# A change to a kernel

A Trainium2 kernel in Tile. Each change is traced through the code before it is run; then its result is given, and at the end why.

## The inputs

From the reference program:

~~~python
kernel_name = 'mk_seq_preln_d1_jaxref_r4_43890f'
_drawn_inputs = setup_inputs
def setup_inputs(seed: int=0):
    np.random.seed(seed)
    _w = jnp.asarray
    def _L0_attn_setup():
        import jax, jax.numpy as jnp
        import numpy as np
        HEADS = 32
        key = jax.random.key(seed)
        ks = jax.random.split(key, 5)
        H = 1024
        B, S = (2, 512)
        w_scale = 1.0 / np.sqrt(H)
        return {'x': jax.random.normal(ks[0], (B, S, H), dtype=jnp.float32), 'attn_qkvw': jax.random.normal(ks[1], (H, 3 * H), dtype=jnp.float32) * w_scale, 'attn_qkvb': jax.random.normal(ks[2], (3 * H,), dtype=jnp.float32) * 0.02, 'attn_ow': jax.random.normal(ks[3], (H, H), dtype=jnp.float32) * w_scale, 'attn_ob': jax.random.normal(ks[4], (H,), dtype=jnp.float32) * 0.02}
    _L0_attn_in = _L0_attn_setup()
    def _L0_ffn_setup():
        import jax, jax.numpy as jnp
        import numpy as np
        D = 1024
        F = 2752
        B, S = (4, 512)
        key = jax.random.key(seed)
        k_x, k_g, k_u, k_d = jax.random.split(key, 4)
        scale = 0.02
        return {'x': jax.random.normal(k_x, (B, S, D), dtype=jnp.float32), 'W_gate': jax.random.normal(k_g, (F, D), dtype=jnp.float32) * scale, 'W_up': jax.random.normal(k_u, (F, D), dtype=jnp.float32) * scale, 'W_down': jax.random.normal(k_d, (D, F), dtype=jnp.float32) * scale}
    _L0_ffn_in = _L0_ffn_setup()
    _d = {'L0_attn_x': _L0_attn_in['x'], 'L0_attn_attn_qkvw': _L0_attn_in['attn_qkvw'], 'L0_attn_attn_qkvb': _L0_attn_in['attn_qkvb'], 'L0_attn_attn_ow': _L0_attn_in['attn_ow'], 'L0_attn_attn_ob': _L0_attn_in['attn_ob'], 'L0_ffn_W_gate': _L0_ffn_in['W_gate'], 'L0_ffn_W_up': _L0_ffn_in['W_up'], 'L0_ffn_W_down': _L0_ffn_in['W_down']}
    _x0 = _d['L0_attn_x']
    _d['L0_attn_x'] = jax.random.normal(jax.random.fold_in(jax.random.key(seed), 1), (2, 1024, 1024), dtype=_x0.dtype)
    del _x0
    return _d
def setup_inputs(seed=0):
    import zlib
    import numpy as np
    out = dict(_drawn_inputs(seed))
    spreads = {}
    factors = {'L0_attn_attn_qkvb': 2.756, 'L0_attn_attn_ob': 2.815}
    for name, (base, spread) in spreads.items():
        noise = np.random.default_rng([zlib.crc32(name.encode()), seed]).standard_normal(out[name].shape)
        drawn = base * np.exp(spread * noise) if base else spread * noise
        out[name] = jnp.asarray(drawn.astype(out[name].dtype))
    for name, factor in factors.items():
        out[name] = (out[name] * factor).astype(out[name].dtype)
    return out
~~~

## The kernel

This version passes the check below. Lines that stand in the diff are not repeated here, as marked.

~~~python
import math
from contextlib import ExitStack
import concourse.bass as bass
import concourse.tile as tile
from concourse import mybir
from concourse._compat import with_exitstack
from concourse.masks import make_identity
F32 = mybir.dt.float32
F32R = mybir.dt.float32r
AF = mybir.ActivationFunctionType
ALU = mybir.AluOpType
AX = mybir.AxisListType
P = 128
HEADS = 32
HD = 32
NH = 512
EPS = 1e-5
PART = 4
DRAM = bass.MemoryType.DRAM
class Steps:
    def __init__(self):
# ... lines 22 to 49 stand in the diff
    tc: tile.TileContext,
    x: bass.AP,
    w_qk: bass.AP,
    w_v: bass.AP,
    b_qk: bass.AP,
    b_v: bass.AP,
    w_o: bass.AP,
    b_o: bass.AP,
    w_gu: bass.AP,
    w_gu_tail: bass.AP,
    w_dn: bass.AP,
    out: bass.AP,
):
    nc = tc.nc
    B, S, H = x.shape
    G = w_qk.shape[0]
# ... lines 66 to 71 stand in the diff
    FT = F - NFULL * P
    assert 2 * FT == P
# ... lines 74 to 80 stand in the diff
    dram = ctx.enter_context(tc.tile_pool(name="dram", bufs=1, space=DRAM))
    psum = ctx.enter_context(tc.tile_pool(name="psum", bufs=1, space=bass.MemoryType.PSUM))
    def ltile(shape, tag, bufs, name, dt=F32):
        return lin.tile(shape, dt, tag=tag, bufs=bufs, name=name)
    def T(name):
# ... lines 86 to 97 stand in the diff
        return const.tile(shape, F32, tag=tag, bufs=bufs, name=name)
    ident = const.tile([P, P], F32, tag="ident", name="ident")
    make_identity(nc, ident)
# ... lines 101 to 128 stand in the diff
        sd = small([P, 1], "sd", 3, f"sd_{name}")
# ... lines 130 to 151 stand in the diff
            nc.sync.dma_start(tiles[t], x[b, t * P : (t + 1) * P, :])
        def norm(t):
# ... lines 154 to 176 stand in the diff
            ps = st[w, s]
            nc.tensor.matmul(
                ps, wqk[b, g][:, w, kc, :], xnT[b, s][:, kc, :], start=(kc == 0), stop=(kc == KC - 1)
            )
            if kc < KC - 1:
                return
            bias = bqk_t[:, w * G + g : w * G + g + 1]
            full = Sm(f"qf_{b}_{g}_{w}_{s}")
            if w == 0:
                nc.vector.tensor_scalar(full, ps, bias, SCALE, ALU.add, ALU.mult)
            else:
                nc.scalar.activation(full, ps, AF.Identity, bias=bias, scale=1.0)
            hi = Sm(f"hi_{b}_{g}_{w}_{s}", F32R)
# ... lines 190 to 199 stand in the diff
                    last = w == 1 and s == NS - 1 and kc == KC - 1
# ... lines 201 to 221 stand in the diff
            nc.tensor.matmul(
                st["ps"],
                xnT[b, t // TB][:, kc, (t % TB) * P : (t % TB + 1) * P],
                st["w"][kc // 4][:, kc % 4, :],
                start=(kc == 0),
                stop=(kc == KC - 1),
            )
            if kc < KC - 1:
# ... lines 230 to 246 stand in the diff
            nc.gpsimd.memset(t[:, kt, :, 1, :], 1.0)
# ... lines 248 to 286 stand in the diff
                nc.tensor.matmul(
                    ps[:, s * NH : (s + 1) * NH],
                    self.q[i][:, qt * P : (qt + 1) * P],
                    self.k[i][:, s * NH : (s + 1) * NH],
                    start=True,
                    stop=True,
                )
            c = i * NT + qt
            nc.vector.tensor_reduce(self.nm[:, c : c + 1], ps, AX.X, ALU.max, negate=True)
        def spread(self):
# ... lines 297 to 309 stand in the diff
                nc.tensor.matmul(
                    ps[:, s * NH : (s + 1) * NH],
                    self.k[i][:, kt * P : (kt + 1) * P],
                    self.q[i][:, s * NH : (s + 1) * NH],
# ... lines 314 to 361 stand in the diff
            nxt = pairs[k + 1] if k + 1 < len(pairs) else None
            rows = []
# ... lines 364 to 478 stand in the diff
            if kc == 0:
                st["ps", which] = lps(f"pg_{b}_{blk}_{c}_{which}")
            ps = st["ps", which]
            nc.tensor.matmul(
                ps, w[:, which, kc, :], st["xT"][:, kc, :], start=(kc == 0), stop=(kc == KC - 1)
            )
            if kc < KC - 1:
                return
            if which == 0:
                sg = Sm(f"sg_{b}_{blk}_{c}")
                if tail:
                    nc.scalar.activation(sg[FT:], ps[:FT], AF.Silu)
# ... lines 491 to 516 stand in the diff
            if ci == 0:
                st["pd"] = lps(f"pd_{b}_{blk}_{pi}_{hf}_{t}")
            r = slice(FT, P) if c == NFULL else slice(0, P)
# ... lines 520 to 539 stand in the diff
        for c in chunks:
            if c % PART == 0:
                q.add(lambda pi=c // PART: alloc_h(pi))
# ... lines 543 to 602 stand in the diff
    from concourse.bass_utils import run_bass_kernel_spmd
    x = np.ascontiguousarray(inputs["L0_attn_x"])
    qkvw = np.asarray(inputs["L0_attn_attn_qkvw"])
    qkvb = np.asarray(inputs["L0_attn_attn_qkvb"])
    ow = np.asarray(inputs["L0_attn_attn_ow"])
    ob = np.ascontiguousarray(inputs["L0_attn_attn_ob"])
    wg = np.asarray(inputs["L0_ffn_W_gate"])
    wu = np.asarray(inputs["L0_ffn_W_up"])
    wd = np.asarray(inputs["L0_ffn_W_down"])
    H = x.shape[-1]
    F = wg.shape[0]
    G = KC = H // P
    NF = F // P
    gu = np.stack([wg, wu])
    arrays = {
        "in_x": x,
        "in_w_qk": np.ascontiguousarray(
            qkvw[:, : 2 * H].reshape(KC, P, 2, G, P).transpose(3, 1, 2, 0, 4)
        ),
        "in_w_v": np.ascontiguousarray(
            qkvw[:, 2 * H :].reshape(KC, P, H).transpose(1, 0, 2)
        ),
        "in_b_qk": np.ascontiguousarray(qkvb[: 2 * H].reshape(2 * G, P).T),
        "in_b_v": np.ascontiguousarray(qkvb[2 * H :]),
        "in_w_o": np.ascontiguousarray(ow.reshape(KC, P, H).transpose(1, 0, 2)),
        "in_b_o": ob,
        "in_w_gu": np.ascontiguousarray(
            gu[:, : NF * P].reshape(2, NF, P, KC, P).transpose(1, 4, 0, 3, 2)
        ),
        "in_w_gu_tail": np.ascontiguousarray(
            gu[:, NF * P :].reshape(2, F - NF * P, KC, P).transpose(3, 2, 0, 1)
        ).reshape(P, KC, 2 * (F - NF * P)),
        "in_w_dn": np.ascontiguousarray(wd.T),
    }
    nc = bacc.Bacc("TRN2", target_bir_lowering=False, num_devices=1, dynamic_dma_scratch_size=1024)
    args = [
        nc.dram_tensor(name, a.shape, mybir.dt.from_np(a.dtype), kind="ExternalInput").ap()
        for name, a in arrays.items()
    ]
    args.append(nc.dram_tensor("out_0", x.shape, F32, kind="ExternalOutput").ap())
    with tile.TileContext(nc) as tc:
        preln_block_kernel(tc, *args)
    r = run_bass_kernel_spmd(nc, [arrays], core_ids=[0])
    return r.results[0]["out_0"]
~~~

## The check

Each version is built for the chip and then run in the instruction-level simulator with its race detector on. The run must end, and the outputs must be finite and agree with the reference within bounds. A version can fail by a data race, a semaphore race, a deadlock, NaN or inf, wrong values, a read of memory that it has not written, or a refusal by the build. The simulator fills memory that was never written with NaN and refuses most reads of bytes that still belong to an earlier tile. Tile gives a tile its slot at its first write; tiles of one tag take their slots in the order in which the code first writes them, while other ready work may be reordered; a deadlock over slots is found when the kernel is built.

## Change 1, to the kernel above

~~~diff
--- before.py
+++ after.py
@@ -22,28 +22,59 @@
         self.items = []
     def add(self, fn, cost=0.0, needs=None, gives=None):
         self.items.append((fn, cost, needs, gives))
+    def slack(self, cost):
+        self.items.append((lambda: None, cost, None, None))
     @property
     def cost(self):
         return sum(i[1] for i in self.items)
-def interleave(done, *queues):
-    at = [0] * len(queues)
-    spent = [0.0] * len(queues)
-    total = [max(q.cost, 1e-9) for q in queues]
-    while True:
-        left = [i for i, q in enumerate(queues) if at[i] < len(q.items)]
-        if not left:
-            return
-        for i in sorted(left, key=lambda i: spent[i] / total[i]):
-            fn, cost, needs, gives = queues[i].items[at[i]]
-            if needs is None or needs in done:
-                fn()
-                at[i] += 1
-                spent[i] += cost
-                if gives is not None:
-                    done.add(gives)
-                break
-        else:
-            raise RuntimeError("the steps wait for each other")
+class Emitter:
+    def __init__(self):
+        self.done = set()
+        self.clock = 0.0
+        self.put_off = []
+    def later(self, delay, fn, gives=None):
+        self.put_off.append((self.clock + delay, len(self.put_off), fn, gives))
+    def settle(self, everything=False):
+        while True:
+            due = [p for p in self.put_off if p is not None and (everything or p[0] <= self.clock)]
+            if not due:
+                return
+            first = min(due, key=lambda p: p[:2])
+            self.put_off[self.put_off.index(first)] = None
+            first[2]()
+            if first[3] is not None:
+                self.done.add(first[3])
+    def run(self, *queues, side=()):
+        spent = {id(q): 0.0 for q in (*side, *queues)}
+        total = {id(q): max(q.cost, 1e-9) for q in (*side, *queues)}
+        while any(q.items for q in queues):
+            left = [q for q in (*side, *queues) if q.items]
+            for q in sorted(left, key=lambda q: spent[id(q)] / total[id(q)]):
+                fn, cost, needs, gives = q.items[0]
+                if needs is None or needs in self.done:
+                    q.items.pop(0)
+                    fn()
+                    spent[id(q)] += cost
+                    self.clock += cost
+                    if gives is not None:
+                        self.done.add(gives)
+                    self.settle()
+                    break
+            else:
+                waiting = [p for p in self.put_off if p is not None]
+                assert waiting, ("the steps wait for each other", [q.items[0][2] for q in left])
+                self.clock = min(p[0] for p in waiting)
+                self.settle()
+class Stream:
+    def __init__(self, bufs):
+        self.bufs, self.loads, self.at = bufs, [], 0
+    def next(self):
+        if self.at < len(self.loads):
+            self.at += 1
+            self.loads[self.at - 1]()
+    def begin(self):
+        for _ in range(self.bufs):
+            self.next()
 @with_exitstack
 def preln_block_kernel(
     ctx: ExitStack,
@@ -66,6 +97,7 @@
     KC = H // P
     NT = S // P
     NS = S // NH
+    NHF = H // NH
     TB = NH // P
     NFULL = w_gu.shape[0]
     F = w_dn.shape[0]
@@ -74,7 +106,8 @@
     HPG = P // HD
     PAIRS = HEADS // 2
     SCALE = 1.0 / math.sqrt(HD)
-    MM4, MM1 = 853.0, 213.0
+    MM4, MM1 = 855.0, 230.0
+    QTR = 4
     const = ctx.enter_context(tc.tile_pool(name="const", bufs=1))
     lin = ctx.enter_context(tc.tile_pool(name="lin", bufs=1))
     att = ctx.enter_context(tc.tile_pool(name="att", bufs=1))
@@ -86,12 +119,16 @@
         return ltile([P, KC, NH], "T", 2, name)
     def D(name):
         return ltile([P, 4, NH], "D", 3, name)
+    def Hs(name):
+        return ltile([P, 4, NH], "H", 2, name)
     def W(name):
         return ltile([P, 2, KC, P], "W", 2, name)
     def X(name):
         return ltile([P, H], "X", 6, name)
     def Sm(name, dt=F32):
         return ltile([P, NH], "S" if dt == F32 else "Sr", 3, name, dt)
+    def Pt(name):
+        return att.tile([P, S], F32, tag="p", bufs=8, name=name)
     def lps(name, shape=(P, NH)):
         return psum.tile(list(shape), F32, tag="lin", bufs=2, name=name)
     def small(shape, tag, bufs, name):
@@ -101,28 +138,24 @@
     eps_t = const.tile([P, 1], F32, tag="eps", name="eps_t")
     nc.vector.memset(eps_t, EPS)
     bqk_t = const.tile([P, 2 * G], F32, tag="bqk", name="bqk_t")
-    nc.sync.dma_start(bqk_t, b_qk)
-    bo_t = const.tile([P, H], F32, tag="bo", name="bo_t")
-    nc.sync.dma_start(bo_t, b_o.partition_broadcast(P))
+    def dtile(shape, name):
+        return dram.tile(shape, F32, tag=name, name=name)
     dq = {
-        (b, g, w, hl): dram.tile([P, S], F32, tag=f"dq{b}_{g}_{w}_{hl}", name=f"dq{b}_{g}_{w}_{hl}")
+        (b, g, w): dtile([2, P, S], f"dq{b}_{g}_{w}")
         for b in range(B)
         for g in range(G)
         for w in range(2)
-        for hl in range(2)
     }
-    dv = {
-        (b, hf): dram.tile([S, NH], F32, tag=f"dv{b}_{hf}", name=f"dv{b}_{hf}")
-        for b in range(B)
-        for hf in range(H // NH)
-    }
-    dctx = [dram.tile([H, S], F32, tag=f"dctx{b}", name=f"dctx{b}") for b in range(B)]
-    dsum = [dram.tile([HEADS, S], F32, tag=f"dsum{b}", name=f"dsum{b}") for b in range(B)]
-    drec = [dram.tile([HEADS, S], F32, tag=f"drec{b}", name=f"drec{b}") for b in range(B)]
-    done = set()
-    def layernorm(src, dst, name):
-        st = small([P, H // NH, nc.vector.BN_STATS_DIM], "st", 3, f"st_{name}")
-        for i in range(H // NH):
+    dv = {(b, hf): dtile([S, NH], f"dv{b}_{hf}") for b in range(B) for hf in range(NHF)}
+    dctx = {(b, i): dtile([H // QTR, S], f"dctx{b}_{i}") for b in range(B) for i in range(QTR)}
+    dsum = {(b, i): dtile([HEADS // QTR, S], f"dsum{b}_{i}") for b in range(B) for i in range(QTR)}
+    drec = {(b, i): dtile([HEADS // QTR, S], f"drec{b}_{i}") for b in range(B) for i in range(QTR)}
+    em = Emitter()
+    wst = Stream(2)
+    dst = Stream(3)
+    def layernorm(src, dst_, name):
+        st = small([P, NHF, nc.vector.BN_STATS_DIM], "st", 3, f"st_{name}")
+        for i in range(NHF):
             nc.vector.bn_stats(st[:, i, :], src[:, i * NH : (i + 1) * NH])
         mv = small([P, nc.vector.BN_AGGR_DIM], "mv", 3, f"mv_{name}")
         nc.vector.bn_aggr(mv, st.rearrange("p a b -> p (a b)"))
@@ -130,22 +163,22 @@
         nc.scalar.activation(sd, mv[:, 1:2], AF.Sqrt, bias=eps_t, scale=1.0)
         rstd = small([P, 1], "rstd", 3, f"rstd_{name}")
         nc.vector.reciprocal(rstd, sd)
-        nc.vector.tensor_scalar(dst, src, mv[:, 0:1], rstd, ALU.subtract, ALU.mult)
+        nc.vector.tensor_scalar(dst_, src, mv[:, 0:1], rstd, ALU.subtract, ALU.mult)
     def transpose_steps(q, dstT, src, t, name):
         def go(hf):
             pt = lps(f"pt_{name}_{hf}", (P, 4, P))
             for i in range(4):
                 kc = hf * 4 + i
                 nc.tensor.transpose(pt[:, i, :], src()[:, kc * P : (kc + 1) * P], ident)
-            dst = dstT()[:, hf * 4 : hf * 4 + 4, t * P : (t + 1) * P]
+            d = dstT()[:, hf * 4 : hf * 4 + 4, t * P : (t + 1) * P]
             if hf % 2 == 0:
-                nc.vector.tensor_copy(dst, pt)
+                nc.vector.tensor_copy(d, pt)
             else:
-                nc.scalar.copy(dst, pt)
+                nc.scalar.copy(d, pt)
         for hf in range(KC // 4):
-            q.add(lambda hf=hf: go(hf), 600.0)
+            q.add(lambda hf=hf: go(hf), 860.0)
     xnT = {}
-    def ln1_steps(q, b):
+    def ln1(b):
         tiles = {}
         def load(t):
             tiles[t] = X(f"x_{b}_{t}")
@@ -154,23 +187,23 @@
             layernorm(tiles[t], tiles[t], f"a{b}_{t}")
         def alloc(s):
             xnT[b, s] = T(f"xnT_{b}_{s}")
-        for t in range(NT + 3):
-            if t < NT:
-                q.add(lambda t=t: load(t))
-            if 0 <= t - 2 < NT:
-                q.add(lambda t=t - 2: norm(t))
-            if 0 <= t - 3 < NT:
-                u = t - 3
-                if u % TB == 0:
-                    q.add(lambda s=u // TB: alloc(s))
-                transpose_steps(
-                    q, lambda s=u // TB: xnT[b, s], lambda u=u: tiles[u], u % TB, f"a{b}_{u}"
-                )
+        def turn(q, u):
+            if u % TB == 0:
+                q.add(lambda: alloc(u // TB))
+            transpose_steps(
+                q, lambda: xnT[b, u // TB], lambda: tiles[u], u % TB, f"a{b}_{u}"
+            )
+        return load, norm, turn
     wqk = {}
-    def load_wqk(b, g):
-        wqk[b, g] = W(f"wqk_{b}_{g}")
-        nc.sync.dma_start(wqk[b, g], w_qk[g])
-    def qk_steps(q, b, g, load_next):
+    def plan_wqk(b, g):
+        def load():
+            wqk[b, g] = W(f"wqk_{b}_{g}")
+            nc.sync.dma_start(wqk[b, g], w_qk[g])
+        wst.loads.append(load)
+    def qk_steps(q, b, g):
+        plan_wqk(b, g)
+        def store(w, s, hl, part):
+            nc.sync.dma_start(dq[b, g, w][hl, :, s * NH : (s + 1) * NH], part.bitcast(F32))
         def project(w, s, kc, st={}):
             if kc == 0:
                 st[w, s] = lps(f"pq_{b}_{g}_{w}_{s}")
@@ -190,10 +223,11 @@
             nc.gpsimd.tensor_copy(hi, full)
             lo = Sm(f"lo_{b}_{g}_{w}_{s}", F32R)
             nc.gpsimd.tensor_tensor(lo, full, hi.bitcast(F32), ALU.subtract)
-            for hl, part in ((0, hi), (1, lo)):
-                nc.sync.dma_start(
-                    dq[b, g, w, hl][:, s * NH : (s + 1) * NH], part.bitcast(F32)
-                )
+            last = w == 1 and s == NS - 1
+            em.later(4000.0, lambda: store(w, s, 0, hi))
+            em.later(5500.0, lambda: store(w, s, 1, lo), ("qk", b, g) if last else None)
+            if last:
+                wst.next()
         for w in range(2):
             for s in range(NS):
                 for kc in range(KC):
@@ -201,21 +235,21 @@
                     q.add(
                         lambda w=w, s=s, kc=kc: project(w, s, kc),
                         MM4,
-                        gives=("qk", b, g) if last else None,
+                        gives=("proj", b, g) if last else None,
                     )
-        if load_next is not None:
-            q.add(load_next)
     def v_steps(q, b, hf):
-        st = {}
-        def load():
-            cols = slice(hf * NH, (hf + 1) * NH)
-            st["w"] = []
-            for i in range(KC // 4):
-                w = D(f"wv_{b}_{hf}_{i}")
-                nc.sync.dma_start(w, w_v[:, 4 * i : 4 * i + 4, cols])
-                st["w"].append(w)
-            st["b"] = Sm(f"bv_{b}_{hf}")
+        st = {"w": {}}
+        cols = slice(hf * NH, (hf + 1) * NH)
+        def load_w(i):
+            st["w"][i] = D(f"wv_{b}_{hf}_{i}")
+            nc.sync.dma_start(st["w"][i], w_v[:, 4 * i : 4 * i + 4, cols])
+        for i in range(KC // 4):
+            dst.loads.append(lambda i=i: load_w(i))
+        def load_b():
+            st["b"] = small([P, NH], "bv", 1, f"bv_{b}_{hf}")
             nc.sync.dma_start(st["b"], b_v[cols].partition_broadcast(P))
+        def store(t, vv):
+            nc.sync.dma_start(dv[b, hf][t * P : (t + 1) * P, :], vv)
         def project(t, kc):
             if kc == 0:
                 st["ps"] = lps(f"pvv_{b}_{hf}_{t}")
@@ -230,17 +264,17 @@
                 return
             vv = Sm(f"vv_{b}_{hf}_{t}")
             nc.vector.tensor_tensor(vv, st["ps"], st["b"], ALU.add)
-            nc.sync.dma_start(dv[b, hf][t * P : (t + 1) * P, :], vv)
-        q.add(load)
+            last = t == NT - 1
+            em.later(3000.0, lambda: store(t, vv), ("v", b, hf) if last else None)
+            if last:
+                for _ in range(KC // 4):
+                    dst.next()
+        q.add(load_b)
         for t in range(NT):
             for kc in range(KC):
-                last = t == NT - 1 and kc == KC - 1
-                q.add(
-                    lambda t=t, kc=kc: project(t, kc), MM4, gives=("v", b, hf) if last else None
-                )
-    vt = {}
+                q.add(lambda t=t, kc=kc: project(t, kc), MM4)
     vones = [
-        const.tile([P, NT, HPG, 2, HD], F32, tag=f"vones{i}", name=f"vones{i}") for i in range(2)
+        const.tile([P, NT, 2, 2, HD], F32, tag=f"vones{i}", name=f"vones{i}") for i in range(2)
     ]
     for t in vones:
         for kt in range(NT):
@@ -248,39 +282,31 @@
     class Pair:
         def __init__(self, b, n):
             self.b, self.n, self.g = b, n, (2 * n) // HPG
-            self.hf = self.g // (G // 2)
+            self.hf = self.g // (G // NHF)
             self.name = f"{b}_{n}"
-        def load(self):
-            b, g = self.b, self.g
-            self.q, self.k = [], []
+            self.v = vones[(b * PAIRS + n) % 2]
+            self.q, self.k, self.m, self.p = [], [], [None, None], {}
+        def load(self, i):
+            r = ((2 * self.n + i) % HPG) * HD
+            for w, tag, to in ((0, "qs", self.q), (1, "ks", self.k)):
+                t = att.tile([P, S], F32R, tag=tag, bufs=4, name=f"{tag}_{self.name}_{i}")
+                src = dq[self.b, self.g, w][0, r : r + HD, :]
+                parts = [[P * S, 2], [0, 2]] if w == 0 else [[0, 2], [P * S, 2]]
+                nc.sync.dma_start(
+                    t.bitcast(F32),
+                    bass.AP(src.tensor, src.offset, [[S, HD], *parts, [1, S]]),
+                )
+                to.append(t)
+        def load_v(self):
             for i in range(2):
-                r = ((2 * self.n + i) % HPG) * HD
-                for w, order, tag, to in ((0, (0, 0, 1, 1), "qs", self.q), (1, (0, 1, 0, 1), "ks", self.k)):
-                    t = att.tile([P, S], F32R, tag=tag, bufs=4, name=f"{tag}_{self.name}_{i}")
-                    for blk, hl in enumerate(order):
-                        nc.sync.dma_start(
-                            t[blk * HD : (blk + 1) * HD, :].bitcast(F32),
-                            dq[b, g, w, hl][r : r + HD, :],
-                        )
-                    to.append(t)
-        def load_v(self):
-            b, g = self.b, self.g
-            if (b, g) in vt:
-                return
-            t = vones[(b * G + g) % 2]
-            c = (g % (G // 2)) * P
-            for j in range(HPG):
+                c = ((2 * self.n + i) * HD) % NH
                 nc.sync.dma_start(
-                    t[:, :, j, 0, :],
-                    dv[b, self.hf][:, c + j * HD : c + (j + 1) * HD].rearrange(
-                        "(c p) n -> p c n", p=P
-                    ),
+                    self.v[:, :, i, 0, :],
+                    dv[self.b, self.hf][:, c : c + HD].rearrange("(c p) n -> p c n", p=P),
                 )
-            vt[b, g] = t
         def start(self):
             self.nm = small([P, HD], "nm", 2, f"nm_{self.name}")
             nc.gpsimd.memset(self.nm, 0.0)
-            self.p = {}
         def rows(self, i, qt):
             ps = psum.tile([P, S], F32, tag="s", bufs=2, name=f"s_{self.name}_{i}_{qt}")
             for s in range(NS):
@@ -297,13 +323,15 @@
             nmT = small([P, HD], "nmT", 2, f"nmT_{self.name}")
             nc.vector.transpose(nmT, self.nm)
             dm = dram.tile([HD, P], F32, tag="dm", bufs=3, name=f"dm_{self.name}")
-            nc.sync.dma_start(dm.rearrange("i (a c) -> a i c", c=HD), nmT)
-            self.m = []
-            for i in range(2):
-                m = att.tile([P, S], F32, tag="m", bufs=4, name=f"m_{self.name}_{i}")
+            def store():
+                nc.sync.dma_start(dm.rearrange("i (a c) -> a i c", c=HD), nmT)
+            def load(i):
+                self.m[i] = att.tile([P, S], F32, tag="m", bufs=4, name=f"m_{self.name}_{i}")
                 src = dm[i * NT : (i + 1) * NT, :].rearrange("i c -> (i c)")
-                nc.sync.dma_start(m, src.partition_broadcast(P))
-                self.m.append(m)
+                nc.sync.dma_start(self.m[i], src.partition_broadcast(P))
+            em.later(3000.0, store)
+            em.later(6500.0, lambda: load(0))
+            em.later(6600.0, lambda: load(1), ("max", self.b, self.n))
         def columns(self, i, kt):
             ps = psum.tile([P, S], F32, tag="s", bufs=2, name=f"t_{self.name}_{i}_{kt}")
             for s in range(NS):
@@ -314,48 +342,49 @@
                     start=True,
                     stop=True,
                 )
-            p = att.tile([P, S], F32, tag="p", bufs=5, name=f"p_{self.name}_{i}_{kt}")
+            p = Pt(f"p_{self.name}_{i}_{kt}")
             nc.vector.tensor_tensor(p, ps, self.m[i], ALU.add)
             nc.scalar.activation(p, p, AF.Exp)
             self.p[i, kt] = p
-        def values(self, kt, s):
-            if kt == 0 and s == 0:
+        def values(self, kt):
+            if kt == 0:
                 self.acc = psum.tile([P, NS, NH], F32, tag="acc", bufs=1, name=f"acc_{self.name}")
-            v = vt[self.b, self.g]
-            for i in range(2):
-                j = (2 * self.n + i) % HPG
-                lhsT = v[:, kt, j, :, :].rearrange("p a n -> p (a n)")
-                nc.tensor.matmul(
-                    self.acc[i * 2 * HD : (i + 1) * 2 * HD, s, :],
-                    lhsT,
-                    self.p[i, kt][:, s * NH : (s + 1) * NH],
-                    start=(kt == 0),
-                    stop=(kt == NT - 1),
-                )
+            for s in range(NS):
+                for i in range(2):
+                    nc.tensor.matmul(
+                        self.acc[i * 2 * HD : (i + 1) * 2 * HD, s, :],
+                        self.v[:, kt, i, :, :].rearrange("p a n -> p (a n)"),
+                        self.p[i, kt][:, s * NH : (s + 1) * NH],
+                        start=(kt == 0),
+                        stop=(kt == NT - 1),
+                    )
         def finish(self):
             cs = att.tile([P, S], F32, tag="cs", bufs=1, name=f"cs_{self.name}")
             nc.scalar.copy(cs, self.acc.rearrange("p a b -> p (a b)"))
-            for i in range(2):
-                h, r = 2 * self.n + i, 2 * i * HD
-                nc.sync.dma_start(dctx[self.b][h * HD : (h + 1) * HD, :], cs[r : r + HD, :])
-                nc.sync.dma_start(dsum[self.b][h : h + 1, :], cs[r + HD : r + HD + 1, :])
+            part, n = divmod(self.n, PAIRS // QTR)
+            def store(i):
+                h, r = 2 * n + i, 2 * i * HD
+                nc.sync.dma_start(dctx[self.b, part][h * HD : (h + 1) * HD, :], cs[r : r + HD, :])
+                nc.sync.dma_start(dsum[self.b, part][h : h + 1, :], cs[r + HD : r + HD + 1, :])
+            em.later(2500.0, lambda: store(0))
+            em.later(2600.0, lambda: store(1), ("ctx", self.b, self.n))
     def attention_steps():
         pairs = [Pair(b, n) for b in range(B) for n in range(PAIRS)]
         queues = []
+        RUN = 2
+        def prep(q, p):
+            q.add(lambda: p.load(0), needs=("qk", p.b, p.g))
+            q.add(lambda: p.load(1))
+            q.add(p.start)
         def row_steps(p):
-            out_ = []
-            for i in range(2):
-                for qt in range(NT):
-                    out_.append((lambda i=i, qt=qt: p.rows(i, qt), 2 * MM1))
-            return out_
-        def prep(q, p):
-            q.add(p.load, needs=("qk", p.b, p.g))
-            q.add(p.start)
+            return [(i, qt) for i in range(2) for qt in range(NT)]
         first = Steps()
         prep(first, pairs[0])
-        for fn, cost in row_steps(pairs[0]):
-            first.add(fn, cost)
+        first.add(pairs[0].load_v, needs=("v", 0, 0))
+        for i, qt in row_steps(pairs[0]):
+            first.add(lambda i=i, qt=qt: pairs[0].rows(i, qt), 2 * MM1)
         first.add(pairs[0].spread)
+        first.slack(9000.0)
         queues.append(first)
         for k, p in enumerate(pairs):
             q = Steps()
@@ -364,115 +393,165 @@
             if nxt is not None:
                 prep(q, nxt)
                 rows = row_steps(nxt)
-            q.add(p.load_v, needs=("v", p.b, p.hf))
             cols = [(kt, i) for kt in range(NT) for i in range(2)]
-            vals = []
+            ready, spread = [], False
             for c, (kt, i) in enumerate(cols):
+                if c == 4 and nxt is not None:
+                    q.add(nxt.load_v, needs=("v", nxt.b, nxt.hf))
                 for _ in range(2 if c > 1 else 0):
                     if rows:
-                        fn, cost = rows.pop(0)
-                        q.add(fn, cost)
+                        j, qt = rows.pop(0)
+                        q.add(lambda p=nxt, j=j, qt=qt: p.rows(j, qt), 2 * MM1)
                         if not rows:
-                            q.add(nxt.spread)
-                q.add(lambda p=p, i=i, kt=kt: p.columns(i, kt), 2 * MM1)
-                if c >= 3:
-                    vkt, vs = divmod(c - 3, 2)
-                    q.add(lambda p=p, a=vkt, s=vs: p.values(a, s), 2 * MM4 / 2)
-            for c in range(len(cols) - 3, len(cols)):
-                vkt, vs = divmod(c, 2)
-                q.add(lambda p=p, a=vkt, s=vs: p.values(a, s), 2 * MM4 / 2)
-            q.add(p.finish, gives=("ctx", p.b, p.n))
+                            spread = True
+                q.add(
+                    lambda p=p, i=i, kt=kt: p.columns(i, kt),
+                    2 * MM1,
+                    needs=("max", p.b, p.n) if c == 0 else None,
+                )
+                if spread and c >= 10:
+                    q.add(nxt.spread)
+                    spread = False
+                if i == 1:
+                    ready.append(kt)
+                if i == 0 and len(ready) == RUN:
+                    for v in ready:
+                        q.add(lambda p=p, v=v: p.values(v), 2 * MM4)
+                    ready = []
+            q.slack(1500.0)
+            for v in ready:
+                q.add(lambda p=p, v=v: p.values(v), 2 * MM4)
+            q.add(p.finish)
             queues.append(q)
         return queues
-    def recip_steps(q, b):
-        def go():
-            cols = HEADS * S // P
-            sm = small([P, cols], "sums", 1, f"sums_{b}")
+    ctxT = {}
+    def prep_ctx(b):
+        q = Steps()
+        def recip(i):
+            cols = HEADS // QTR * S // P
+            sm = small([P, cols], "sums", 2, f"sums_{b}_{i}")
             flat = lambda d: d.rearrange("h s -> (h s)").rearrange("(p c) -> p c", p=P)
-            nc.sync.dma_start(sm, flat(dsum[b]))
-            rc = small([P, cols], "recs", 1, f"recs_{b}")
-            nc.vector.reciprocal(rc, sm)
-            nc.sync.dma_start(flat(drec[b]), rc)
-        q.add(go, needs=("ctx", b, PAIRS - 1))
-    def oproj_steps(q, b, blk, st):
-        c0 = blk * NH
-        def load():
-            st["c"] = T(f"ctx_{b}_{blk}")
-            nc.sync.dma_start(
-                st["c"], dctx[b][:, c0 : c0 + NH].rearrange("(g p) n -> p g n", p=P)
-            )
-            for i in range(2):
-                r = D(f"rec_{b}_{blk}_{i}")
-                for j in range(HPG):
-                    src = drec[b][:, c0 : c0 + NH].rearrange("(g j) n -> j g n", j=HPG)
-                    nc.sync.dma_start(
-                        r[j * HD : (j + 1) * HD, :, :],
-                        src[j, i * 4 : i * 4 + 4, :].partition_broadcast(HD),
-                    )
-                part = st["c"][:, i * 4 : i * 4 + 4, :]
-                nc.gpsimd.tensor_tensor(part, part, r, ALU.mult)
+            nc.sync.dma_start(sm, flat(dsum[b, i]))
+            rc = small([P, cols], "recs", 2, f"recs_{b}_{i}")
+            def go():
+                nc.vector.reciprocal(rc, sm)
+                nc.sync.dma_start(flat(drec[b, i]), rc)
+            em.later(4000.0, go, ("rec", b, i))
+        def alloc(blk):
+            ctxT[b, blk] = T(f"ctx_{b}_{blk}")
+        def load(blk, i):
+            cols = slice(blk * NH, (blk + 1) * NH)
+            n = KC // QTR
+            part = ctxT[b, blk][:, i * n : (i + 1) * n, :]
+            nc.sync.dma_start(part, dctx[b, i][:, cols].rearrange("(g p) n -> p g n", p=P))
+            rec = att.tile([P, n, NH], F32, tag="rec", bufs=1, name=f"rec_{b}_{blk}_{i}")
+            for j in range(HPG):
+                src = drec[b, i][:, cols].rearrange("(g j) n -> j g n", j=HPG)
+                nc.sync.dma_start(
+                    rec[j * HD : (j + 1) * HD, :, :], src[j].partition_broadcast(HD)
+                )
+            nc.gpsimd.tensor_tensor(part, part, rec, ALU.mult)
+        per = PAIRS // QTR
+        free = {(0, 0): ("proj", B - 1, G - 1), (0, 1): ("proj", B - 1, G - 1)}
+        for i in range(QTR):
+            q.add(lambda i=i: recip(i), needs=("ctx", b, (i + 1) * per - 1))
+            for blk in range(NS):
+                if blk == 1 and i < QTR - 1:
+                    continue
+                first_blk = [blk] if blk == 0 else []
+                if blk == 0:
+                    if i == 0:
+                        q.add(lambda: alloc(0), needs=("T", b, 0))
+                    q.add(lambda i=i: load(0, i), needs=("rec", b, i), gives=("prep", b, 0, i))
+                else:
+                    q.add(lambda: alloc(1), needs=("T", b, 1))
+                    for ii in range(QTR):
+                        q.add(lambda ii=ii: load(1, ii), gives=("prep", b, 1, ii))
+        return q
+    def oproj_steps(q, b, blk, st, xtile):
+        st["w"] = {}
+        def load_w(hf, i):
+            st["w"][hf, i] = D(f"wo_{b}_{blk}_{hf}_{i}")
+            nc.sync.dma_start(st["w"][hf, i], w_o[:, 4 * i : 4 * i + 4, hf * NH : (hf + 1) * NH])
+        for hf in range(NHF):
+            for i in range(KC // 4):
+                dst.loads.append(lambda hf=hf, i=i: load_w(hf, i))
+        def load_b(hf):
+            st["bo", hf] = Sm(f"bo_{b}_{blk}_{hf}")
+            nc.sync.dma_start(st["bo", hf], b_o[hf * NH : (hf + 1) * NH].partition_broadcast(P))
         def load_x(t):
             u = blk * TB + t
-            st["x", t] = X(f"x1_{b}_{u}")
+            st["x", t] = xtile(f"x1_{b}_{u}")
             nc.sync.dma_start(st["x", t], x[b, u * P : (u + 1) * P, :])
-            nc.gpsimd.tensor_tensor(st["x", t], st["x", t], bo_t, ALU.add)
-        def load_w(hf):
-            st["w"] = []
-            for i in range(KC // 4):
-                w = D(f"wo_{b}_{blk}_{hf}_{i}")
-                nc.sync.dma_start(w, w_o[:, 4 * i : 4 * i + 4, hf * NH : (hf + 1) * NH])
-                st["w"].append(w)
+            for hf in range(NHF):
+                xs = st["x", t][:, hf * NH : (hf + 1) * NH]
+                nc.gpsimd.tensor_tensor(xs, xs, st["bo", hf], ALU.add)
         def project(hf, t, g):
             if g == 0:
                 st["ps"] = lps(f"po_{b}_{blk}_{hf}_{t}")
             nc.tensor.matmul(
                 st["ps"],
-                st["c"][:, g, t * P : (t + 1) * P],
-                st["w"][g // 4][:, g % 4, :],
+                ctxT[b, blk][:, g, t * P : (t + 1) * P],
+                st["w"][hf, g // 4][:, g % 4, :],
                 start=(g == 0),
                 stop=(g == G - 1),
             )
             if g == G - 1:
                 xs = st["x", t][:, hf * NH : (hf + 1) * NH]
                 nc.vector.tensor_tensor(xs, st["ps"], xs, ALU.add)
-        def norm(t):
-            st["n", t] = X(f"xn2_{b}_{blk}_{t}")
-            layernorm(st["x", t], st["n", t], f"f{b}_{blk}_{t}")
+                if t == TB - 1:
+                    for _ in range(KC // 4):
+                        dst.next()
+        for hf in range(NHF):
+            q.add(lambda hf=hf: load_b(hf))
+        for t in range(TB):
+            q.add(lambda t=t: load_x(t))
+        q.slack(6000.0)
+        n = KC // QTR
+        for hf in range(NHF):
+            for t in range(TB):
+                for g in range(G):
+                    needs = ("prep", b, blk, g // n) if hf == 0 and t == 0 and g % n == 0 else None
+                    q.add(lambda hf=hf, t=t, g=g: project(hf, t, g), MM4, needs=needs)
+                if hf == NHF - 1:
+                    q.add(lambda t=t: norm2(b, blk, t, st))
+        q.add(lambda: None, gives=("oproj", b, blk))
+    def norm2(b, blk, t, st):
+        st["n", t] = X(f"xn2_{b}_{blk}_{t}")
+        layernorm(st["x", t], st["n", t], f"f{b}_{blk}_{t}")
+    def turn_steps(q, b, blk, st):
         def alloc():
             st["xT"] = T(f"xn2T_{b}_{blk}")
-        q.add(load)
+        q.add(alloc, gives=("T", b + 1, 0) if blk == NS - 1 else None)
         for t in range(TB):
-            q.add(lambda t=t: load_x(t))
-        for hf in range(H // NH):
-            q.add(lambda hf=hf: load_w(hf))
-            for t in range(TB):
-                for g in range(G):
-                    q.add(lambda hf=hf, t=t, g=g: project(hf, t, g), MM4)
-                if hf == 1 and t > 0:
-                    if t == 1:
-                        q.add(alloc)
-                    q.add(lambda t=t - 1: norm(t))
-                    if t > 1:
-                        transpose_steps(
-                            q, lambda: st["xT"], lambda t=t - 2: st["n", t], t - 2, f"f{b}_{blk}_{t - 2}"
-                        )
-        transpose_steps(
-            q, lambda: st["xT"], lambda: st["n", TB - 2], TB - 2, f"f{b}_{blk}_{TB - 2}"
-        )
-        q.add(lambda: norm(TB - 1))
-        transpose_steps(
-            q, lambda: st["xT"], lambda: st["n", TB - 1], TB - 1, f"f{b}_{blk}_{TB - 1}"
-        )
+            transpose_steps(q, lambda: st["xT"], lambda t=t: st["n", t], t, f"f{b}_{blk}_{t}")
     chunks = list(range(NFULL + 1))
     parts = [chunks[i : i + PART] for i in range(0, len(chunks), PART)]
-    def load_gu(st, b, blk, c):
-        w = W(f"gu_{b}_{blk}_{c}")
-        if c < NFULL:
-            nc.sync.dma_start(w, w_gu[c])
-        else:
-            nc.sync.dma_start(w[:, 0, :, :], w_gu_tail)
-        st["gu", c] = w
     def ffn_steps(q, b, blk, st):
+        def load_gu(c):
+            w = W(f"gu_{b}_{blk}_{c}")
+            if c < NFULL:
+                nc.sync.dma_start(w, w_gu[c])
+            else:
+                nc.sync.dma_start(w[:, 0, :, :], w_gu_tail)
+            st["gu", c] = w
+        def load_d(pi, hf):
+            part = parts[pi]
+            w = D(f"wd_{b}_{blk}_{pi}_{hf}")
+            r0 = part[0] * P
+            cols = slice(hf * NH, (hf + 1) * NH)
+            nf = min(len(part), NFULL - part[0])
+            nc.sync.dma_start(
+                w[:, :nf, :], w_dn[r0 : r0 + nf * P, cols].rearrange("(c p) n -> p c n", p=P)
+            )
+            if nf < len(part):
+                nc.sync.dma_start(w[FT:, nf, :], w_dn[r0 + nf * P : F, cols])
+            st["wd", pi, hf] = w
+        for c in chunks:
+            wst.loads.append(lambda c=c: load_gu(c))
+        for pi in range(len(parts)):
+            for hf in range(NHF):
+                dst.loads.append(lambda pi=pi, hf=hf: load_d(pi, hf))
         def gate_up(c, which, kc):
             tail = c == NFULL
             w = st["gu", c]
@@ -491,26 +570,18 @@
                 else:
                     nc.scalar.activation(sg, ps, AF.Silu)
                 st["sg"] = sg
+            h = st["h", c // PART]
             if which == 1:
-                h = st["h", c // PART]
                 nc.vector.tensor_tensor(h[:, c % PART, :], ps, st["sg"], ALU.mult)
+                wst.next()
             elif tail:
-                h = st["h", c // PART]
                 nc.vector.tensor_tensor(h[FT:, c % PART, :], ps[FT:], st["sg"][FT:], ALU.mult)
+                wst.next()
         def alloc_h(pi):
-            st["h", pi] = ltile([P, PART, NH], "H", 2, f"h_{b}_{blk}_{pi}")
-        def load_d(pi, hf):
-            part = parts[pi]
-            w = D(f"wd_{b}_{blk}_{pi}_{hf}")
-            r0 = part[0] * P
-            cols = slice(hf * NH, (hf + 1) * NH)
-            nf = min(len(part), NFULL - part[0])
-            nc.sync.dma_start(
-                w[:, :nf, :], w_dn[r0 : r0 + nf * P, cols].rearrange("(c p) n -> p c n", p=P)
-            )
-            if nf < len(part):
-                nc.sync.dma_start(w[FT:, nf, :], w_dn[r0 + nf * P : F, cols])
-            st["wd", hf] = w
+            st["h", pi] = Hs(f"h_{b}_{blk}_{pi}")
+        def store(t):
+            u = blk * TB + t
+            nc.sync.dma_start(out[b, u * P : (u + 1) * P, :], st["x", t])
         def down(pi, hf, t, ci):
             part = parts[pi]
             c = part[ci]
@@ -520,20 +591,19 @@
             nc.tensor.matmul(
                 st["pd"],
                 st["h", pi][r, ci, t * P : (t + 1) * P],
-                st["wd", hf][r, ci, :],
+                st["wd", pi, hf][r, ci, :],
                 start=(ci == 0),
                 stop=(ci == len(part) - 1),
             )
             if ci == len(part) - 1:
                 xs = st["x", t][:, hf * NH : (hf + 1) * NH]
                 nc.vector.tensor_tensor(xs, st["pd"], xs, ALU.add)
-                if pi == len(parts) - 1 and hf == 1:
-                    u = blk * TB + t
-                    nc.sync.dma_start(out[b, u * P : (u + 1) * P, :], st["x", t])
+                if pi == len(parts) - 1 and hf == NHF - 1:
+                    em.later(1500.0, lambda: store(t))
+                if t == TB - 1:
+                    dst.next()
         def down_steps(pi):
-            for hf in range(H // NH):
-                q.add(lambda hf=hf: load_d(pi, hf))
-            for hf in range(H // NH):
+            for hf in range(NHF):
                 for t in range(TB):
                     for ci in range(len(parts[pi])):
                         q.add(lambda hf=hf, t=t, ci=ci: down(pi, hf, t, ci), MM4)
@@ -543,60 +613,86 @@
             for which in range(2 if c < NFULL else 1):
                 for kc in range(KC):
                     q.add(lambda c=c, w=which, kc=kc: gate_up(c, w, kc), MM4)
-            if c + 2 in chunks:
-                q.add(lambda c=c + 2: load_gu(st, b, blk, c))
             if c % PART == 0 and c > 0:
                 down_steps(c // PART - 1)
+            if c == NFULL and blk == NS - 1:
+                q.add(lambda: None, gives=("T", b + 1, 1))
+        q.slack(4000.0)
         down_steps(len(parts) - 1)
-    def tail_steps(q, b):
-        recip_steps(q, b)
-        for blk in range(NS):
-            st = {}
-            q.add(lambda st=st, blk=blk: (load_gu(st, b, blk, 0), load_gu(st, b, blk, 1)))
-            oproj_steps(q, b, blk, st)
-            ffn_steps(q, b, blk, st)
+    def joined(qs):
+        out_ = Steps()
+        for k in qs:
+            out_.items.extend(k.items)
+        return out_
     with tc.manual_schedule():
-        head = Steps()
-        head.add(lambda: load_wqk(0, 0))
-        ln1_steps(head, 0)
-        head.add(lambda: load_wqk(0, 1))
-        qk_steps(head, 0, 0, None)
-        interleave(done, head)
-        fill = Steps()
-        def group_steps(b, gs):
-            for g in gs:
-                if (b, g) == (0, 0):
-                    continue
-                nb, ng = (b, g + 1) if g + 1 < G else (b + 1, 0)
-                nxt = (lambda nb=nb, ng=ng: load_wqk(nb, ng)) if nb < B else None
-                qk_steps(fill, b, g, nxt)
+        head, fill, keep_qk = Steps(), Steps(), Steps()
+        load, norm, turn = ln1(0)
+        for t in range(4):
+            head.add(lambda t=t: load(t))
+        head.add(lambda: (nc.sync.dma_start(bqk_t, b_qk), wst.begin()))
+        for t in range(NT):
+            if t == 0:
+                head.add(lambda: norm(0))
+            if t + 1 < NT:
+                head.add(lambda t=t + 1: norm(t))
+            turn(head, t)
+            if t + 4 < NT:
+                head.add(lambda t=t + 4: load(t))
+        head.add(dst.begin)
+        qk_steps(head, 0, 0)
         v_steps(fill, 0, 0)
-        group_steps(0, range(0, G // 2))
+        for g in range(1, G // 2):
+            qk_steps(fill, 0, g)
         v_steps(fill, 0, 1)
-        group_steps(0, range(G // 2, G))
-        ln1_steps(fill, 1)
+        load1, norm1, turn1 = ln1(1)
+        for g in range(G // 2, G):
+            qk_steps(fill, 0, g)
+            if g == G - 2:
+                for t in range(4):
+                    fill.add(lambda t=t: load1(t))
+        for t in range(NT):
+            if t == 0:
+                fill.add(lambda: norm1(0))
+                fill.add(lambda: norm1(1))
+                fill.slack(5000.0)
+            if t + 2 < NT:
+                fill.add(lambda t=t + 2: norm1(t))
+            turn1(fill, t)
+            if t + 4 < NT:
+                fill.add(lambda t=t + 4: load1(t))
         v_steps(fill, 1, 0)
-        group_steps(1, range(0, G // 2))
+        for g in range(0, G // 2):
+            qk_steps(fill, 1, g)
         v_steps(fill, 1, 1)
-        group_steps(1, range(G // 2, G))
+        for g in range(G // 2, G):
+            qk_steps(fill if g < G - 1 else keep_qk, 1, g)
+        keep_qk.add(lambda: None, gives=("T", 0, 0))
+        keep_qk.add(lambda: None, gives=("T", 0, 1))
+        def tail(q, b, both):
+            sts = [{} for _ in range(NS)]
+            if both:
+                oproj_steps(q, b, 0, sts[0], X)
+                oproj_steps(q, b, 1, sts[1], Pt)
+            for blk in range(NS):
+                if not both:
+                    oproj_steps(q, b, blk, sts[blk], X)
+                    q.slack(6000.0)
+                turn_steps(q, b, blk, sts[blk])
+                q.slack(1500.0)
+                ffn_steps(q, b, blk, sts[blk])
+        ffn0, ffn1, keep = Steps(), Steps(), Steps()
+        tail(ffn0, 0, False)
+        while keep.cost < 30 * MM4:
+            keep.items.insert(0, ffn0.items.pop())
+        tail(ffn1, 1, False)
         queues = attention_steps()
-        def joined(qs):
-            out_ = Steps()
-            for k in qs:
-                out_.items.extend(k.items)
-            return out_
-        interleave(done, joined(queues[: PAIRS + 2]), fill)
-        ffn0 = Steps()
-        tail_steps(ffn0, 0)
-        keep = Steps()
-        spare = 30 * MM4
-        while keep.cost < spare:
-            keep.items.insert(0, ffn0.items.pop())
-        interleave(done, joined(queues[PAIRS + 2 :]), ffn0)
-        ffn1 = Steps()
-        tail_steps(ffn1, 1)
-        interleave(done, keep)
-        interleave(done, ffn1)
+        em.run(head)
+        em.run(joined(queues[: PAIRS + 1]), fill)
+        prep0, prep1 = prep_ctx(0), prep_ctx(1)
+        em.run(joined(queues[PAIRS + 1 :]), joined([keep_qk, ffn0]), side=(prep0, prep1))
+        em.run(keep, side=(prep1,))
+        em.run(ffn1, side=(prep1,))
+        em.settle(True)
 def kernel(**inputs):
     import numpy as np
     import concourse.bacc as bacc
~~~

### Trace

1. Hunks in order.
- `Steps.slack`, `Emitter`, `Stream` replace `interleave`: Python emission order only; no memory.
- `NHF`, `QTR = 4`, new costs: numbers only.
- `Hs` names the old "H" ring (2 bufs). `Pt` takes att tag "p" from 5 to 8 bufs.
- `bo_t` is removed and the `bqk_t` load moves. DRAM tiles are regrouped: `dq` [2,P,S], and `dctx`, `dsum`, `drec` in quarters.
- ln1 is split into load, norm, turn. W loads go through `wst`, D loads through `dst`.
- qk stores are deferred by `em.later`. The v bias moves from an "S" tile to new const tag "bv".
- `vones` shrinks to [P, NT, 2, 2, HD], one per pair parity. q/k loads use a hand-built DRAM access pattern.
- `values` covers both column halves. PSUM tags "s" (2), "acc" (1), "lin" (2) keep their sizes.
- `prep_ctx`: tags "sums" and "recs" go to 2 bufs, and att tag "rec" is new.
- oproj, turn and ffn are rearranged. The main schedule becomes five `em.run` calls.

2. Emission. Can `Emitter.run` hit its assertion? In the second run, `fill` has no `needs`, so it always drains, giving qk and v through `em.later`. When pair 0 waits on `("max", 0, 0)`, the deferred entry from `spread` is pending, and the `else` branch advances the clock to it. In the third run, `prep0` waits for `("T", 0, 0)`, given after `keep_qk`. `ffn0` then waits for `("prep", 0, 0, 0)`, which comes after `("rec", 0, 0)`, itself deferred. `prep1` waits for `("T", 1, 0)`, given by `turn_steps` with blk 1 of b 0, and for `("T", 1, 1)`, given near c == NFULL of that block. The last run has `ffn1` waiting on `prep1`, whose context keys are in `done` or put off. No closed wait appears in the Python order.

3. q/k load. `[[S, HD], [P*S, 2], [0, 2], [1, S]]` over `dq` [2, P, S], offset row r: 32 rows, two halves P*S apart, repeated. The destination is [128, 1024] in partition order, but the source walks 32 rows as its outermost dim. Does destination partition p receive (row, hl, repeat) = (p//4, (p//2)%2, p%2)? For q that gives four consecutive partitions hi, hi, lo, lo. For k, `[[0,2],[P*S,2]]` gives hi, lo, hi, lo. The contraction over 128 partitions pairs hi·hi, hi·lo, lo·hi, lo·lo for each row, so the sum is the same product as before with the rows permuted equally on both sides. Sizes: 32*2*2*1024 = 128*1024. The repeated reads are on the source side, which the Trainium skill's DMA page allows. The values close.

4. vones. Pair parity picks the tile, and `load_v` for the next pair writes slot 0 of the axis `[:, :, i, 0, :]` for i = 0, 1. The ones are memset at `t[:, kt, :, 1, :]`. The lhsT is `[:, kt, i, :, :]`, 64 columns: 32 values, 32 ones. The output halves `i*64:(i+1)*64` match `finish`: context at r, sums at r+32. `c = ((2n+i)*32) % 512`: n = 7 gives 448 and 480, n = 8 gives 0 and 32, with `hf` moving from 0 to 1 there. This closes.

5. Quarters. PAIRS // QTR = 4; pair 5 goes to part 1, n = 1, and rows h*32 with h = 2, 3. A quarter holds 256 rows and 8 sums. `recip` has 8*1024/128 = 64 columns. Context chunks are g = 2i, 2i+1, and `src[j]` has two heads j and 4+j, as chunk and partition group require. This closes.

6. Space. The growth is p +12288, rec +4096 and bv +2048, against bo −4096, vones −8192 and sums/recs −1024. The net is +5120 bytes per partition, so the full total is needed.
S = 1024, because `setup_inputs` redraws x as (2, 1024, 1024).
lin:
- T: 8*512*4 = 16384, times 2 = 32768.
- D: 8192 times 3 = 24576.
- H: 8192 times 2 = 16384.
- W: 2*8*128*4 = 8192, times 2 = 16384.
- X: 4096 times 6 = 24576.
- S and Sr: 2048 times 3 each = 12288.
lin sum = 126976.
att:
- qs and ks: 4096 times 4 each = 32768.
- m: 4096 times 4 = 16384.
- p: 4096 times 8 = 32768.
- cs: 4096.
- rec: 2*512*4 = 4096.
att sum = 90112. The two pools make 217088.
const, large entries:
- ident 512, bqk 64.
- vones: 8*2*2*32*4 = 4096, times 2 = 8192.
- bv 2048.
- nm and nmT: 128 times 2 each = 512.
- sums and recs: 256 times 2 each = 1024.
Sum = 12352. Running total 229440.
Small entries at 32-byte padding: eps 32; st (48, padded to 64) times 3 = 192; mv, sd, rstd 96 each = 288. Sum 512. Total 229952.

7. Limit. The Trainium skill's SBUF page gives 224 KiB active per partition on trn2, which is 229376 bytes, before the DMA scratch. The builder call has `dynamic_dma_scratch_size=1024`; if that is 1024 bytes per partition, 228352 remain. The new total is 576 bytes over the physical size and 1600 over the reduced one. Do the padding or the BN dimensions decide it? Without eps, st, mv, sd and rstd altogether the sum is 229440, still 64 over 229376.

8. Cross-check against the passing code. Its total is 229952 − 5120 = 224832, under 228352, so this accounting agrees with that version building. Could two tags share bytes? `const`, `lin` and `att` are all entered on the same ExitStack for the whole kernel, and each tag holds its own `bufs` slots. Is a counted tag never allocated? "rec" is used by `load` in `prep_ctx`, "bv" by `load_b`, "p" by `columns`, and "H" by `alloc_h`; each is reached. The `Pt` argument for x tiles is unused because `both` is False, but that changes no size.

9. Remaining places. PSUM: s is 2 slots of 2 banks, acc 2 banks, lin 2 banks, making 8. `wst` starts with 2 loads and advances once per finished chunk; the W order is projections, then gate/up chunks, matching use. `dst` starts with the two v tiles and the first tile of the next plan in 3 slots, each later load following a release. Neither ring shows a certain cycle.

10. Weighing. The index changes, the hand-built pattern and the emission keys close. The decisive place is the deepened "p" ring together with "rec" and "bv": SBUF needs 229952 bytes where at most 229376 exist, on every schedule. The allocator is expected to refuse the kernel before any simulated instruction.

Verdict before the run: the build refuses it (chance of passing: 5 in 100).

### Result

The version was refused by the build.

~~~text
ValueError: Not enough space for pool "att" with 88 kb per partition, max_allocated=0 in MemoryType.SB. There was 86.28125 kb per partition left
  Pool allocated at kernel.py:113
  line 740, in kernel: preln_block_kernel(tc, *args)
~~~

## Trying a fix

Steps 6, 7 and 10 found it: "att" needs 88 kb, 86.28125 remain, 1760 bytes short. Seven "p" slots free 4096; five suffice. Ring "X" is overcommitted too: four `x1` tiles outlive four `xn2` tiles written before any transpose, eight for six slots, so two norms must follow transposes.

~~~diff
--- before.py
+++ after.py
@@ -129,5 +129,5 @@
         return ltile([P, NH], "S" if dt == F32 else "Sr", 3, name, dt)
     def Pt(name):
-        return att.tile([P, S], F32, tag="p", bufs=8, name=name)
+        return att.tile([P, S], F32, tag="p", bufs=7, name=name)
     def lps(name, shape=(P, NH)):
         return psum.tile(list(shape), F32, tag="lin", bufs=2, name=name)
@@ -514,5 +514,5 @@
                     needs = ("prep", b, blk, g // n) if hf == 0 and t == 0 and g % n == 0 else None
                     q.add(lambda hf=hf, t=t, g=g: project(hf, t, g), MM4, needs=needs)
-                if hf == NHF - 1:
+                if hf == NHF - 1 and t < 2:
                     q.add(lambda t=t: norm2(b, blk, t, st))
         q.add(lambda: None, gives=("oproj", b, blk))
@@ -526,4 +526,6 @@
         for t in range(TB):
             transpose_steps(q, lambda: st["xT"], lambda t=t: st["n", t], t, f"f{b}_{blk}_{t}")
+            if t + 2 < TB:
+                q.add(lambda t=t + 2: norm2(b, blk, t, st))
     chunks = list(range(NFULL + 1))
     parts = [chunks[i : i + PART] for i in range(0, len(chunks), PART)]
~~~

Pool "att" falls to 84 kb, 2336 bytes below what remains. `values` frees four "p" tiles whenever five are live, so seven slots cannot lock. In "X", tiles 2 and 3 of `xn2` now follow the transposes of 0 and 1, so six slots hold four `x1` and two `xn2`. The remaining risk is the hand-built q/k source pattern, which the refused build never exercised, and the deferred stores. Chance of passing: 77 in 100.

The patched version was refused by the build.

~~~text
ValueError: Unable to balance aps with more than 3 dims for APs qs_0_0_0_441 and dq0_0_0_77 with shapes [128, 1, 1, 1024] and [32, 2, 2, 1024]; aps [[1024, 128], [1, 1], [1, 1], [1, 1024]] and [[1024, 32], [131072, 2], [0, 2], [1, 1024]]
  Generated at kernel.py:295
  line 741, in kernel: with tile.TileContext(nc) as tc:
~~~

### A second try, on top of the first

The run shows the first space fault gone, and another one that it hid now shows. `qs_0_0_0` is 128 partitions of 1024 words, shape [128, 1, 1, 1024]; the `bass.AP` over `dq0_0_0` is [32, 2, 2, 1024] with steps 1024, 131072, 0 and 1. No neighbouring pair of those steps merges, so four dims remain where at most three balance. The line `parts = ...` in `Pair.load` set it off, for q and k alike. A repair must supply both hi/lo orders with simple sources. Four copies of `HD` partitions do so: q takes 0, 0, 1, 1 and k takes 0, 1, 0, 1. A three-dim form could split the destination's partitions over two dims, which the Trainium skill's "DMA: Bandwidth & Descriptors" page warns against. The regrouped `dq` stays.

~~~diff
--- before.py
+++ after.py
@@ -291,10 +291,10 @@
             for w, tag, to in ((0, "qs", self.q), (1, "ks", self.k)):
                 t = att.tile([P, S], F32R, tag=tag, bufs=4, name=f"{tag}_{self.name}_{i}")
-                src = dq[self.b, self.g, w][0, r : r + HD, :]
-                parts = [[P * S, 2], [0, 2]] if w == 0 else [[0, 2], [P * S, 2]]
-                nc.sync.dma_start(
-                    t.bitcast(F32),
-                    bass.AP(src.tensor, src.offset, [[S, HD], *parts, [1, S]]),
-                )
+                for blk in range(4):
+                    hl = blk // 2 if w == 0 else blk % 2
+                    nc.sync.dma_start(
+                        t[blk * HD : (blk + 1) * HD, :].bitcast(F32),
+                        dq[self.b, self.g, w][hl, r : r + HD, :],
+                    )
                 to.append(t)
         def load_v(self):
~~~

Each copy is now 32 rows of 1024 words on both sides, the form that the passing version used. The matmuls again pair hi·hi, hi·lo, lo·hi and lo·lo, with rows aligned between q and k. No space changes. More copies sit on the sync queue, but each follows its stores and feeds later reads. What remains at risk is another build refusal or a deferred step not yet reached by a run. Chance of passing: 82 in 100.

The patched version passed the check.

The run confirms a build within capacity, four-copy q/k loads that are accepted, and finite, matching outputs; the patched version was not run on a chip. The patch cures the faults for the check. It gives up one "p" slot, the single-copy loads and two early `norm2` calls. The "X" hunk was not tested alone. Drawing "bv" from "S", as before, would also free 2048 bytes, untried.

## Why change 1 failed

The deciding rule for space is that all SBUF pools open at the same time share one partition: att gets only what const and lin leave. The Trainium skill's SBUF page gives 224 KiB less the scratch. The passing version kept within it with five "p" slots and no "rec" or "bv" tag.

The first try's run showed a second rule, stated by its message: a DMA's two sides must balance in at most three dims. Before the change, each 32-row block had its own copy with two dims on both sides.

On a chip. The build refuses this version, so no program exists and nothing reaches a chip.

The trace in hindsight. The forecast was right. Steps 6 and 7 decided it: the att sum of 90112 is exactly the reported 88 KiB.

Step 7 is slightly off with "1600 over the reduced one": the message gives 1760. With the trace's 139840 for const and lin, the usable total is 228192, not 228352. Which bytes make up the 160 is not printed. The small entries and the reading of `dynamic_dma_scratch_size=1024` were guesses. Step 8's conclusion holds, because 224832 still fits.

One sentence of step 2 is false, without effect on the verdict. Pair 0's wait on `("max", 0, 0)` does not need the `else` branch: `first.slack(9000.0)` follows `spread` and moves the clock past the last deferred entry at 6600, so `settle` gives the key before that step is reached.

Step 3 counted elements and their order but not dims, so its "The values close" and step 10's claim that the hand-built pattern closes missed a build refusal that the space fault hid. Step 9 examined `wst` and `dst` but not "X", where the code has four `x1` and four `xn2` tiles live over six slots. No run showed that lock by itself. The patched version's pass covers the regrouped DRAM tiles, the emission order and the remaining rings, with the "p" ring, the "X" order and the q/k loads all changed.

To carry over. When a change deepens a ring or adds a tag in a kernel near the SBUF limit, sum every SBUF pool open at the same time in bytes per partition, netting removed tiles, and compare with 224 KiB less the DMA scratch. For a hand-built DMA pattern, also count the dims that remain after merging, and go on to the other rings once one fault is found.
